# A change to a kernel

A Trainium2 kernel in raw Bass. Each change is traced through the code before it is run; then its result is given, and at the end why.

## The inputs

From the reference program:

~~~python
kernel_name = 'mk_sandwich_d1_jaxref_r4_b545b0'
~~~

The reference program's inputs, by name, type and shape:

~~~text
L0_attn_X: float32 [2, 2048, 512]
L0_attn_ln_w: float32 [512]
L0_attn_ln_b: float32 [512]
L0_attn_W_in: float32 [512, 1536]
L0_attn_b_in: float32 [1536]
L0_attn_W_out: float32 [512, 512]
L0_attn_b_out: float32 [512]
L0_ffn_gate_w: float32 [512, 8]
L0_ffn_w1: float32 [8, 512, 256]
L0_ffn_b1: float32 [8, 256]
L0_ffn_w2: float32 [8, 256, 512]
L0_ffn_b2: float32 [8, 512]
L0_ffn_shared_w1: float32 [512, 512]
L0_ffn_shared_b1: float32 [512]
L0_ffn_shared_w2: float32 [512, 512]
L0_ffn_shared_b2: float32 [512]
~~~

## The kernel

This version passes the check below. Parts that the changes do not touch are left out, as marked.

~~~python
from contextlib import ExitStack
import numpy as np
import concourse.bass as bass
from concourse import mybir
P = 128
F32 = mybir.dt.float32
F32R = mybir.dt.float32r
U32 = mybir.dt.uint32
I32 = mybir.dt.int32
AX = mybir.AxisListType
ALU = mybir.AluOpType
ACT = mybir.ActivationFunctionType
EPS = 1e-5
THETA = 10000.0
KB = 1024
EARLY = (1, 3, 5, 6, 7)
def sandwich_kernel(nc, X, ln_w, ln_b, W_in, b_in, W_out, b_out, gate_w, w1, b1, w2, b2,
                    sw1, sb1, sw2, sb2, b_q, rope_tok, rope_feat, identity, before, bias_parts,
                    out):
    B, S, D = X.shape
    E, _, H = w1.shape
    SH = sw1.shape[1]
    N = B * S
    KD, KH, KS = D // P, H // P, SH // P
    GT = 4
    G = GT * P
    NG = N // G
    GB = NG // B
    NT = N // P
    R = P
    NRT = 2 * NT + E
    PRE = NRT - 2
    NX = 4
# ... lines 34 to 63 stand in the diff
            t = nc.alloc_sbuf_tensor_at(name, shape, dt, offset=base + kept[0])
            n = 4
            for s in shape[1:]:
                n *= s
            kept[0] += (n + 31) // 32 * 32
            assert kept[0] <= int(207.8 * KB), kept[0]
            return t
        def sem(name):
# ... lines 72 to 77 stand in the diff
        half, ones = keep("half", [P, 8]), keep("ones", [P, 1])
        bst, mv = keep("bst", [P, GT, 6]), keep("mv", [P, NG, GT, 2])
        vp, rs, nm = keep("vp", [P, 2, GT]), keep("rs", [P, NG, 2, GT]), keep("nm", [P, NG, GT])
        ssq, rn = [keep(f"ssq{i}", [P, 1]) for i in range(2)], [keep(f"rn{i}", [P, 1]) for i in range(2)]
        acol = keep("acol", [P, B, KD])
        zst, zmv = keep("zst", [P, GT, 6]), keep("zmv", [P, GT, 2])
        zv, zr, znm = keep("zv", [P, GT]), keep("zr", [P, GT]), keep("znm", [P, NG, GT])
# ... lines 85 to 98 stand in the diff
        h_lo = [at(f"h_lo{i}", 56 + 16 * i, [P, KD, G], F32R) for i in range(2)]
        xg = [at(f"xg{i}", 80 + 8 * i, [P, GT, D]) for i in range(2)]
# ... lines 101 to 122 left out
        lgt = at("lgt", 104, [P, G])
        gwp = at("gwp", 106, [P, KD, P], F32R)
        n_hi, n_lo = at("n_hi", 160, [P, KD, G], F32R), at("n_lo", 168, [P, KD, G], F32R)
# ... lines 126 to 134 stand in the diff
        hot_q = [at(f"hot_q{i}", 135 + HT * P * 4 / KB * i, [P, HT, P], F32R) for i in range(2)]
        hot_a = [at(f"hot_a{i}", 139 + HT * NRT * 4 / KB * i, [P, HT, NRT], F32R) for i in range(2)]
        zero_q, zero_a = at("zero_q", 141.25, [P, P], F32R), at("zero_a", 141.75, [P, 2 * IDW], F32R)
        at_f = at("at_f", 142.375, [P, NT, 2])
        tiles, tiles_to, base_e, one_e = (at(n, 142.625 + i / 32, [P, E]) for i, n in enumerate(
            ("tiles", "tiles_to", "base_e", "one_e")))
        a_f, q_f = (at(n, 142.75 + i / 4, [P, 2, NT]) for i, n in enumerate(("a_f", "q_f")))
        slot_i, a_i, q_i = (at(n, 143.25 + i / 4, [P, 2, NT], I32) for i, n in enumerate(("slot_i", "a_i", "q_i")))
        slot_f, owner_f = at("slot_f", 134, [P, 2, NT]), at("owner_f", 129, [P, NRT])
# ... lines 144 to 170 stand in the diff
        gl, sp_, o_ = bank[2], bank[3:5], bank[5:8]
        rank_ps, ids_ps = bank[2], bank[0]
        xt_ps, th_ps, h_ps, oe_ps = bank[0:2], (bank[2], bank[7]), bank[3:5], bank[5:7]
        def q_use(g, m):
            return KD * g + m + (1 if g > GB else 0)
# ... lines 176 to 190 left out
        f_use = {what: n for n, what in enumerate(f_order)}
        f_buf = {n: n % 2 for n in range(len(f_order))}
# ... lines 193 to 202 stand in the diff
        w_hi_done, w_split = sem("w_hi_done"), sem("w_split")
        o_raw_in, wo_hi_done, wo_split = sem("o_raw_in"), sem("wo_hi_done"), sem("wo_split")
# ... lines 205 to 214 left out
        q_full, q_free = sem("q_full"), sem("q_free")
# ... lines 216 to 223 left out
        x2_stored, n3_stored, f_stored = [sem(f"x2_stored{i}") for i in range(2)], sem("n3_stored"), [sem(f"f_stored{i}") for i in range(2)]
# ... lines 225 to 227 left out
        s_in, s_hi_done, s_split = [sem(f"s_in{i}") for i in range(2)], sem("s_hi_done"), sem("s_split")
        s_full, s_free, hs_hi_done, hs_split = sem("s_full"), sem("s_free"), sem("hs_hi_done"), sem("hs_split")
        step, marks_ready, counts_full, exp_ready, gap_ready = (
            sem("step"), sem("marks_ready"), sem("counts_full"), sem("exp_ready"), sem("gap_ready"))
# ... lines 232 to 235 left out
        row_in, may_gather = [sem(f"row_in{i}") for i in range(NX)], sem("may_gather")
        xt_full, xt_free, x_hi_done = sem("xt_full"), sem("xt_free"), sem("x_hi_done")
        hp_full, hp_free, hc_free = sem("hp_full"), sem("hp_free"), sem("hc_free")
# ... lines 239 to 253 stand in the diff
            chunks = [W_in[k * P:(k + 1) * P, (1 + c) * D:(2 + c) * D] for c in range(2) for k in range(KD)]
            chunks += [W_in[k * P:(k + 1) * P, 0:D] for k in range(KD)]
# ... lines 256 to 316 left out
            def load_s(i, lo):
                sp.dma_start(lo[:, :, :].rearrange("p k h -> p (k h)").bitcast(F32), ws_dram[i]).then_inc(s_in[i], 16)
            sp.wait_ge(q_stored[0], 16 * NG // 2)
            sp.wait_ge(q_full, q_use(NG - 2, KD - 1) + 1)
            load_q(0)
            sp.wait_ge(q_rotated, NG)
            sp.wait_ge(q_free, 2 + q_use(NG - 1, KD - 1) + 1)
# ... lines 324 to 326 left out
            sp.wait_ge(q_full, q_use(NG - 1, KD - 1) + 1)
# ... lines 328 to 330 left out
            def store_f(g, j):
                n = f_use[g, j]
                sp.wait_ge(o_free, 3 + o_use["o", g, j] + 1)
                sp.dma_start(f_tiles[GT * g + j], fo[f_buf[n]][:, :]).then_inc(f_stored[f_buf[n]], 16)
            for s in range(NG):
# ... lines 336 to 341 stand in the diff
                    store_f(g, 1)
                sp.wait_ge(x2_ready, GT * (s + 1))
                sp.dma_start(out_groups[s], z[s % 2][:, :, :]).then_inc(x2_stored[s % 2], 16)
# ... lines 345 to 352 left out
                sp.dma_start(n3_groups[s], n3[:, :, :]).then_inc(n3_stored, 16)
            def load_expert(e):
                for i in range(2):
# ... lines 356 to 361 stand in the diff
            load_expert(5)
            sp.wait_ge(n3_ready, GT * NG)
            sp.dma_start(n3_groups[s], n3[:, :, :]).then_inc(n3_stored, 16)
# ... lines 365 to 372 left out
            sp.wait_ge(s_full, h_use(7, KS - 1) + 1)
# ... lines 374 to 378 left out
            sp.wait_ge(f_stored[1], 16 * sum(b == 1 for b in f_buf.values()))
            sp.wait_ge(t2_full, t2_use(s, KD) + 1)
            load_expert(6)
            store_f(7, 2)
# ... lines 383 to 425 stand in the diff
                c, k = (n // KD, n % KD)
# ... lines 427 to 430 left out
                dst = wkv_hi[:, c, k, :] if c < 2 else wq_hi[:, k, :]
                act.activation(dst, stage[n][:, :], ACT.Copy).then_inc(w_hi_done, 1)
            def front_split(f, u):
                for k in range(KD):
# ... lines 435 to 438 left out
                    act.activation(hb[k % 2][:, :], tp[k % 2][:, :], ACT.Identity, bias=lnb[:, k:k + 1],
                                   scale=lnw[:, k:k + 1]).then_inc(tp_free, 1)
                    if k == 0 and f >= 2:
                        act.wait_ge(q_full, q_use(f - 2, KD - 1) + 1)
# ... lines 443 to 494 left out
            def first_norm(g, js):
                act.wait_ge(nm_ready, g + 1)
                act.wait_ge(x_in[g % 2], 16 * (NG // 2 + g // 2 + 1))
                for j in js:
                    if g >= 1:
                        act.wait_ge(o_free, 3 + o_use["y", g - 1, j] + 1)
                    act.activation(n1[:, j, :], xg[g % 2][:, j, :], ACT.Identity, bias=nm[:, g, j:j + 1],
                                   scale=rs[:, g, 1, j:j + 1]).then_inc(n1_raw, 1)
# ... lines 503 to 516 left out
            def norm_x2(g):
# ... lines 518 to 521 left out
                for j in range(GT):
                    act.activation(n3[:, j, :], z[g % 2][:, j, :], ACT.Identity, bias=xnm[:, j:j + 1],
                                   scale=xr_[:, j:j + 1]).then_inc(n3_ready, 1)
# ... lines 525 to 543 left out
            for s in range(NG):
# ... lines 545 to 556 left out
                what, g = fill.get(s, (None, None))
# ... lines 558 to 579 left out
            act.activation(gd[:, :], gd[:, :], ACT.Exp).then_inc(exp_ready, 1)
# ... lines 581 to 585 left out
            def x_hi_part(i, u):
                act.wait_ge(xt_full, i + 1)
                act.activation(x_hi[u][:, :], xt_ps[u][:, :], ACT.Copy).then_inc(x_hi_done, 1)
            def gelu_e(i, u):
                act.wait_ge(hc_free, i + 1)
                act.activation(hg[u][:, :], hc[u][:, :], ACT.Gelu).then_inc(hp_free, 1)
# ... lines 592 to 607 stand in the diff
                if n >= 2:
                    act.wait_ge(hc_split, n - 1)
                act.activation(hsc[m % 2][:, :], sp_[m % 2][:, :], ACT.Gelu, bias=sb1c[:, m:m + 1]).then_inc(sc_free, 1)
                if m == 0 and i > 0:
                    act.wait_ge(fc_full, GT * i)
                act.wait_ge(sc_free, 2 + n + 1)
                act.activation(hc_hi[:, m, :], hsc[m % 2][:, :], ACT.Copy).then_inc(hc_hi_done, 1)
# ... lines 615 to 654 stand in the diff
            def done(ins):
                count[0] += 1
                ins.then_inc(step, 1)
                dve.wait_ge(step, count[0])
            def bc(ap, shape):
                return ap.to_broadcast(shape)
            def by_expert(ap):
                return bc(ap.rearrange("p (e o) -> p e o", o=1), [P, E, NT])
            def lo_part(n):
                c, k = (n // KD, n % KD)
                hi, lo = (wkv_hi[:, c, k, :], wkv_lo[:, c, k, :]) if c < 2 else (wq_hi[:, k, :], wq_lo[:, k, :])
                dve.wait_ge(w_hi_done, n + 1)
                dve.tensor_tensor(lo, stage[n][:, :], hi.bitcast(F32), ALU.subtract).then_inc(w_split, 1)
# ... lines 668 to 836 left out
            def f_out(g, j):
                n, o = f_use[g, j], o_use["o", g, j]
                u = f_buf[n]
                before_it = sum(f_buf[i] == u for i in range(n))
                if before_it:
                    dve.wait_ge(f_stored[u], 16 * before_it)
# ... lines 843 to 848 stand in the diff
                z_tile(s, 1)
# ... lines 850 to 871 left out
            def expert_lo(es):
                for e in es:
                    for i in range(2):
                        dve.wait_ge(we_hi_done, 2 * w_order.index(e) + i + 1)
                        lo = we[:, e, 2 * i + 1, :]
# ... lines 877 to 929 left out
            done(dve.tensor_tensor(owner_cmp[:, :, :], bc(iota_a[:, :].rearrange("p (a o) -> p a o", o=1), [P, NRT, E]),
                                   bc(tiles_to[:, :].rearrange("p (o e) -> p o e", o=1), [P, NRT, E]), ALU.is_ge))
# ... lines 932 to 937 stand in the diff
            def per_tile(x, w):
                return bc(x.rearrange("p (o w) -> p o w", o=1), [P, HT, w])
            dve.sem_inc(hot_used, 2)
            for b in range(2 * NT // HT):
# ... lines 942 to 949 left out
                if b in (4, 7, 10, 13):
# ... lines 951 to 970 stand in the diff
            def x_lo_part(i, u):
# ... lines 972 to 974 left out
            def h_out(i, u, e):
# ... lines 976 to 979 left out
                dve.tensor_tensor(hc[u][:, :], h_ps[u][:, 0:H], row, ALU.add).then_inc(hc_free, 1)
# ... lines 981 to 984 left out
            def o_out(i, u, e):
                if i >= NRO:
                    dve.wait_ge(r_stored[i % NRO], 16 * (i // NRO))
                dve.wait_ge(oe_full, i + 1)
# ... lines 989 to 1007 left out
            def nc_lo_parts(i):
                for k in range(KD):
                    dve.wait_ge(nc_hi_done, KD * i + k + 1)
                    dve.tensor_tensor(nc_lo[:, k, :], tp[k % 2][:, :], nc_hi[:, k, :].bitcast(F32), ALU.subtract)\
                       .then_inc(tc_free, 1)
            def hc_lo_part(i, m):
# ... lines 1014 to 1075 stand in the diff
            def front_rs(f):
                pool.wait_ge(var_ready, f + 1)
                pool.tensor_tensor(rs[:, f, :, :], vp[:, :, :], half[:, 0:2 * GT].rearrange("p (c t) -> p c t", c=2),
                                   ALU.pow).then_inc(rs_ready, 1)
# ... lines 1080 to 1085 left out
            def rnorm(g, j):
                pool.wait_ge(ssq_ready, GT * g + j + 1)
                pool.tensor_tensor(rn[j % 2][:, :], ssq[j % 2][:, :], half[:, 0:1], ALU.pow).then_inc(rn_ready, 1)
# ... lines 1089 to 1147 left out
            def split_s(i, hi, lo):
                for h in range(2):
                    pool.wait_ge(s_hi_done, 2 * (1 - i) + h + 1)
# ... lines 1151 to 1156 left out
            for s in range(NG):
# ... lines 1158 to 1163 left out
                if s == 0:
                    split_s(1, s2_hi, s2_lo)
# ... lines 1166 to 1208 stand in the diff
                for j in range(GT):
                    last = pe.transpose(dst[:, j * P:(j + 1) * P], src[:, j, k * P:(k + 1) * P], ident[:, :])
                return last
# ... lines 1212 to 1217 left out
            def turn(f):
                pe.wait_ge(h_normed, f + 1)
                for k in range(KD):
                    n = KD * f + k
                    pe.wait_ge(tp_free, n + 1)
                    transposes(tp[n % 2], hn, k).then_inc(tp_full, 1)
# ... lines 1224 to 1305 left out
            def shared_h(g, m):
# ... lines 1307 to 1312 left out
                dst = sp_[n % 2][:, :]
# ... lines 1314 to 1325 left out
            for s in range(NG):
# ... lines 1327 to 1334 left out
                what, g = fill.get(s, (None, None))
# ... lines 1336 to 1396 left out
            def o_of(i, u, e):
# ... lines 1398 to 1404 left out
                last.then_inc(oe_full, 1)
# ... lines 1406 to 1420 left out
                o_of(i - 1, 1 - u, e_before)
# ... lines 1422 to 1431 stand in the diff
                    n = KS * i + m
                    pe.wait_ge(sc_free, n + 1)
# ... lines 1434 to 1439 left out
            def late_o(i):
                pe.wait_ge(hc_split, KS * (i + 1))
                for j in range(GT):
                    n = GT * i + j
                    pe.wait_ge(fc_free, n + 1)
                    c = slice(j * P, (j + 1) * P)
                    product(oe_ps[n % 2][:, :], lambda k: hc_hi[:, k, c], lambda k: hc_lo[:, k, c],
                            lambda k: c2_hi[:, k, :], lambda k: c2_lo[:, k, :]).then_inc(fc_full, 1)
            pe.wait_ge(xt_free, NRT)
# ... lines 1449 to 1470 left out
def kernel(**inputs):
# ... lines 1472 to 1475 left out
    Bn, S, D = a["L0_attn_X"].shape
# ... lines 1477 to 1491 left out
    E = a["L0_ffn_b2"].shape[0]
# ... lines 1493 to 1504 left out
~~~

## The check

Each version is built for the chip and then run in the instruction-level simulator with its race detector on. The run must end, and the outputs must be finite and agree with the reference within bounds. A version can fail by a data race, a semaphore race, a deadlock, NaN or inf, wrong values, a read of memory that it has not written, or a refusal by the build. The simulator fills memory that was never written with NaN and refuses most reads of bytes that still belong to an earlier tile.

## Change 1, to the kernel above

~~~diff
--- before.py
+++ after.py
@@ -34,30 +34,31 @@
     HT = 4
     NRO = 3
     IDW = NRT + 8
+    NW = D + 2
     assert D == 4 * P and G == 512 and SH == D and H == 2 * P and E == 8 and NG == 8 and GB == 4
     LATE = tuple(g for g in range(NG) if g not in EARLY)
     def grouped(ap):
         return ap.rearrange("(g t p) d -> g p t d", p=P, t=GT)
     x_groups = grouped(X.rearrange("b s d -> (b s) d"))
     out_groups = grouped(out.rearrange("b s d -> (b s) d"))
+    out_tiles = out.rearrange("b s d -> (b s) d").rearrange("(t p) d -> t p d", p=P)
     def dram(name, shape):
         return nc.dram_tensor(name, shape, F32, kind="Internal").ap()
-    n3_dram, f_dram = dram("n3_scratch", (N, D)), dram("f_scratch", (N, D))
+    n3_dram, f_dram = dram("n3_scratch", (N, NW)), dram("f_scratch", (N + 4 * P, D))
     q_dram = dram("q_scratch", (NG, P, KD * G))
-    r_dram = dram("routed_scratch", (2 * N + NRT, D))
-    r_groups = [grouped(r_dram[c * N:(c + 1) * N, :]) for c in range(2)]
     we_dram = dram("expert_scratch", (E, 2, P, KD * H))
     ws_dram = dram("shared_scratch", (2, P, KD * SH))
     b2_dram = dram("b2_scratch", (E, D))
-    n3_groups = grouped(n3_dram)
-    f_tiles = f_dram.rearrange("(t p) d -> t p d", p=P)
-    f_groups = grouped(f_dram)
+    n3_groups = grouped(n3_dram[:, 0:D])
+    gates_out = n3_dram[:, D:NW].rearrange("(t p) c -> p t c", p=P)
+    f_tiles = f_dram[0:N, :].rearrange("(t p) d -> t p d", p=P)
+    f_groups = grouped(f_dram[0:N, :])
     tok_groups = grouped(rope_tok)
     feat_groups = rope_feat.rearrange("c p (g t) -> g p c t", t=G)
     ctx = ExitStack()
     with ctx:
         base = (nc.sbuf_base + 31) // 32 * 32
-        kept = [200 * KB]
+        kept = [int(200.125 * KB)]
         def at(name, kb, shape, dt=F32):
             return nc.alloc_sbuf_tensor_at(name, shape, dt, offset=base + int(kb * KB))
         def keep(name, shape, dt=F32):
@@ -72,6 +73,7 @@
             return ctx.enter_context(nc.semaphore(name))
         bank = [ctx.enter_context(nc.psum_tensor(f"bank{i}", [P, 512], F32)) for i in range(8)]
         ident = keep("ident", [P, P])
+        upper_at = kept[0]
         upper, ones_f = keep("upper", [P, P]), keep("ones_f", [P, P])
         pick = keep("pick", [P, E])
         lnw, lnb, bq, sb1c = (keep(n, [P, KD]) for n in ("lnw", "lnb", "bq", "sb1c"))
@@ -85,14 +87,22 @@
         xst, xmv = keep("xst", [P, GT, 6]), keep("xmv", [P, GT, 2])
         xv, xr_, xnm = keep("xv", [P, GT]), keep("xr_", [P, GT]), keep("xnm", [P, GT])
         gw = keep("gw", [P, KD, E])
+        lg_at = kept[0]
         lg = keep("lg", [P, GT, E])
         mx, mi = keep("mx", [P, GT, 8]), keep("mi", [P, GT, 8], U32)
+        tops_at = kept[0]
         tops, top_at = keep("tops", [P, NT, 2]), keep("top_at", [P, NT, 2], U32)
-        picked = keep("picked", [P, 2, NT])
+        picked = keep("picked", [P, NT, 2])
         owner, ids, dst = keep("owner", [P, NRT], I32), keep("ids", [P, NRT], U32), keep("dst", [P, NRT], U32)
-        iota_e, iota_a, iota_q = keep("iota_e", [P, E]), keep("iota_a", [P, NRT]), keep("iota_q", [P, P])
+        iota_e, iota_a = keep("iota_e", [P, E]), keep("iota_a", [P, NRT])
+        iota_q_at = kept[0]
+        iota_q = keep("iota_q", [P, P])
         iota_c, token = keep("iota_c", [P, NT]), keep("token", [P, NT])
         gd = keep("gd", [P, NT])
+        spare = nc.alloc_sbuf_tensor_at("spare", [P, NRT], F32, offset=base + upper_at)
+        second = nc.alloc_sbuf_tensor_at("second", [P, NRT], F32, offset=base + lg_at)
+        gate_of = nc.alloc_sbuf_tensor_at("gate_of", [P, NRT], F32, offset=base + tops_at)
+        prior = nc.alloc_sbuf_tensor_at("prior", [P, NRT], I32, offset=base + iota_q_at)
         wkv_hi, wkv_lo = at("wkv_hi", 0, [P, 2, KD, D], F32R), at("wkv_lo", 16, [P, 2, KD, D], F32R)
         wq_hi, wq_lo = at("wq_hi", 32, [P, KD, D], F32R), at("wq_lo", 40, [P, KD, D], F32R)
         h_hi = [at(f"h_hi{i}", 48 + 16 * i, [P, KD, G], F32R) for i in range(2)]
@@ -126,9 +136,10 @@
         s1_hi, s1_lo = at("s1_hi", 112, [P, KD, SH], F32R), at("s1_lo", 120, [P, KD, SH], F32R)
         s2_hi, s2_lo = at("s2_hi", 144, [P, KS, D], F32R), at("s2_lo", 152, [P, KS, D], F32R)
         NHS = 3
-        hs = [at(f"hs{i}", 176 + 2 * i, [P, G]) for i in range(NHS)]
-        hs_hi, hs_lo = at("hs_hi", 182, [P, KS, G], F32R), at("hs_lo", 190, [P, KS, G], F32R)
-        fo = [at("fo0", 198, [P, D]), at("fo1", 110, [P, D])]
+        hs = [at(f"hs{i}", 176.125 + 2 * i, [P, G]) for i in range(NHS)]
+        hs_hi, hs_lo = at("hs_hi", 182.125, [P, KS, G], F32R), at("hs_lo", 190.125, [P, KS, G], F32R)
+        fo = [at("fo0", 198.125, [P, D]), at("fo1", 110, [P, D])]
+        zero_d = at("zero_d", 72, [P, D])
         m1, m2, ms, upto, total, slot, mk = (at(n, 128 + i, [P, E, NT]) for i, n in enumerate(
             ("m1", "m2", "ms", "upto", "total", "slot", "mk")))
         owner_cmp = at("owner_cmp", 130, [P, NRT, E])
@@ -144,27 +155,24 @@
         id_c, id_sum, id_add = at("id_c", 128, [P, 2, NRT]), at("id_sum", 128.5625, [P, NRT]), at("id_add", 129.5, [P, NRT])
         we = at("we", 0, [P, E, 4, KD * H], F32R)
         b2b = at("b2b", 144, [P, E, D])
-        xr = [at(f"xr{i}", 160 + 2 * i, [P, D]) for i in range(NX)]
-        b1b = at("b1b", 168, [P, E, H])
-        x_hi, x_lo = ([at(f"{n}{i}", kb_ + 2 * i, [P, D], F32R) for i in range(2)] for n, kb_ in (("x_hi", 176), ("x_lo", 180)))
-        hg = [at(f"hg{i}", 184 + i, [P, H]) for i in range(2)]
-        hc = [at(f"hc{i}", 186 + i, [P, H]) for i in range(2)]
-        g_hi, g_lo = ([at(f"{n}{i}", kb_ + i, [P, H], F32R) for i in range(2)] for n, kb_ in (("g_hi", 188), ("g_lo", 190)))
-        ro = [at(f"ro{i}", 192 + 2 * i, [P, D]) for i in range(NRO)]
-        NR = 3
-        r1, r2 = ([at(f"{n}_{i}", kb_ + 8 * i, [P, GT, D]) for i in range(NR)] for n, kb_ in (("r1", 0), ("r2", 24)))
-        fsh = [at(f"fsh{i}", 48 + 8 * i, [P, GT, D]) for i in range(2)]
-        n3c = [at(f"n3c{i}", 64 + 8 * i, [P, GT, D]) for i in range(2)]
+        xr = [at(f"xr{i}", 160 + 2.03125 * i, [P, NW]) for i in range(NX)]
+        b1b = at("b1b", 168.125, [P, E, H])
+        x_hi, x_lo = ([at(f"{n}{i}", kb_ + 2 * i, [P, D], F32R) for i in range(2)] for n, kb_ in (("x_hi", 176.125), ("x_lo", 180.125)))
+        hg = [at(f"hg{i}", 184.125 + i, [P, H]) for i in range(2)]
+        hc = [at(f"hc{i}", 186.125 + i, [P, H]) for i in range(2)]
+        g_hi, g_lo = ([at(f"{n}{i}", kb_ + i, [P, H], F32R) for i in range(2)] for n, kb_ in (("g_hi", 188.125), ("g_lo", 190.125)))
+        ro = [at(f"ro{i}", 192.125 + 2 * i, [P, D]) for i in range(NRO)]
+        f = [at(f"f{g}", 8 * g, [P, GT, D]) for g in range(NG)]
+        n3c = [at(f"n3c{i}", kb_, [P, GT, D]) for i, kb_ in enumerate((128, 64, 72))]
         nc_hi, nc_lo = at("nc_hi", 80, [P, KD, G], F32R), at("nc_lo", 88, [P, KD, G], F32R)
         c1_hi, c1_lo = at("c1_hi", 96, [P, KD, SH], F32R), at("c1_lo", 104, [P, KD, SH], F32R)
         c2_hi, c2_lo = at("c2_hi", 112, [P, KS, D], F32R), at("c2_lo", 120, [P, KS, D], F32R)
-        c_raw = [at(f"c_raw{i}", 128 + 8 * i, [P, KD, SH]) for i in range(2)]
+        c_raw = [at(f"c_raw{i}", kb_, [P, KD, SH]) for i, kb_ in enumerate((136, 164))]
         hsc = [at(f"hsc{i}", 144 + 2 * i, [P, G]) for i in range(2)]
         hc_hi, hc_lo = at("hc_hi", 148, [P, KS, G], F32R), at("hc_lo", 156, [P, KS, G], F32R)
-        f = [at(f"f{i}", 164 + 8 * i, [P, GT, D]) for i in range(2)]
-        y = [at(f"y{i}", 180 + 8 * i, [P, GT, D]) for i in range(2)]
-        fst, fmv = at("fst", 196, [P, GT, 6]), at("fmv", 196.25, [P, GT, 2])
-        fv, fr, fnm = (at(n, 196.5 + i / 32, [P, GT]) for i, n in enumerate(("fv", "fr", "fnm")))
+        fst, fmv = at("fst", 192.125, [P, NT, 6]), at("fmv", 193, [P, NT, 2])
+        fr, fnm = at("fr", 193.25, [P, NT]), at("fnm", 193.5, [P, NT])
+        fv = at("fv", 193.75, [P, NT])
         tp = bank[0:2]
         NB_KV = 4
         kv_ps, q_ps = bank[2:6], bank[6:8]
@@ -193,10 +201,32 @@
         f_buf[len(f_order) - 1] = 0
         def h_use(g, m):
             return KS * h_order.index(g) + m
+        assert len(LATE) == 3
+        e_tiles = [(g, j) for g in EARLY for j in range(GT)]
+        places = [(what, i, m) for i in range(len(LATE)) for what in ("h", "o") for m in range(GT)]
+        def beside(counts):
+            upto = [sum(counts[:n]) for n in range(len(counts) + 1)]
+            assert upto[-1] == len(e_tiles)
+            return {what: e_tiles[upto[n]:upto[n + 1]] for n, what in enumerate(places)}
+        measured = beside((0, 0, 0, 2, 1, 1, 1, 1, 2, 2, 2, 2, 0, 0, 0, 0, 2, 2, 1, 1, 0, 0, 0, 0))
+        normed_in = beside((0, 0, 0, 0, 0, 0, 1, 1, 1, 1, 1, 1, 2, 2, 1, 1, 0, 1, 1, 1, 2, 2, 1, 0))
+        runs = {(what, i, m): [[(LATE[i], m)]] * (what == "o") + [[(g, c) for c in range(GT)] for g, j in measured[what, i, m]
+                                                                  if j == GT - 1] for what, i, m in places}
+        fv_order = [run for what in places for run in runs[what]]
+        fv_use = {run[0]: n for n, run in enumerate(fv_order)}
+        fnm_order = [tile for run in fv_order for tile in run]
+        fnm_use = {tile: n for n, tile in enumerate(fnm_order)}
+        y_of, tile_before = {}, []
+        for what, i, m in places:
+            y_of[what, i, m] = tile_before + normed_in[what, i, m]
+            tile_before = [(LATE[i], m)] if what == "o" else []
+        y_order = [tile for what in places for tile in y_of[what]] + tile_before
+        y_use = {tile: n for n, tile in enumerate(y_order)}
+        f_loads = (EARLY[0], LATE[0], EARLY[1], EARLY[2], LATE[1], EARLY[3], LATE[2], EARLY[4])
         w_order = (3, 4, 0, 5, 1, 2, 7, 6)
         front_in, consts_in, late_in, rows_in = sem("front_in"), sem("consts_in"), sem("late_in"), sem("rows_in")
         consts_set, iotas_set = sem("consts_set"), sem("iotas_set")
-        HALF_SET, ONES_SET, PICK_SET, GATE_ZERO, ZEROS_SET = range(1, 6)
+        HALF_SET, ONES_SET, PICK_SET, GATE_ZERO, F_ZERO, ZEROS_SET = range(1, 7)
         x_in = [sem(f"x_in{i}") for i in range(2)]
         rt_in, rf_in = [sem(f"rt_in{i}") for i in range(2)], [sem(f"rf_in{i}") for i in range(2)]
         raw_in = [sem(f"raw_in{i}") for i in range(KD + 2)]
@@ -239,15 +269,15 @@
         th_full, th_free, g_hi_done = sem("th_full"), sem("th_free"), sem("g_hi_done")
         oe_full, oe_free = sem("oe_full"), sem("oe_free")
         r_stored, dst_ready = [sem(f"r_stored{i}") for i in range(NRO)], sem("dst_ready")
+        zero_stored, gates_ready, gates_stored = sem("zero_stored"), sem("gates_ready"), sem("gates_stored")
+        gate_ready, r_gated, r_landed = sem("gate_ready"), sem("r_gated"), sem("r_landed")
         c_split = sem("c_split")
-        n3c_in, fsh_in = ([sem(f"{n}{i}") for i in range(2)] for n in ("n3c_in", "fsh_in"))
-        got = [sem(f"got{i}") for i in range(NR)]
+        n3c_in, f_in = [sem(f"n3c_in{i}") for i in range(len(LATE))], [sem(f"f_in{i}") for i in range(NG // 2)]
         tc_full, tc_free, nc_hi_done = sem("tc_full"), sem("tc_free"), sem("nc_hi_done")
         sc_full, sc_free, hc_hi_done, hc_split = sem("sc_full"), sem("sc_free"), sem("hc_hi_done"), sem("hc_split")
-        fc_full, fc_free, f_done = sem("fc_full"), sem("fc_free"), sem("f_done")
-        fv_ready, fr_ready, fnm_ready, y_normed = (
-            sem(n) for n in ("fv_ready", "fr_ready", "fnm_ready", "y_normed"))
-        stored = [sem(f"stored{i}") for i in range(2)]
+        fc_full, fc_free = sem("fc_full"), sem("fc_free")
+        fv_ready, fr_ready, fnm_ready = sem("fv_ready"), sem("fr_ready"), sem("fnm_ready")
+        y_normed, stored = sem("y_normed"), sem("stored")
         block = ctx.enter_context(nc.Block())
         @block.sync
         def _(sp):
@@ -336,6 +366,13 @@
                 if s + 2 < NG:
                     sp.wait_ge(o_full, o_use["y", s, GT - 1] + 1)
                     load_q(s + 2)
+                if s == 2:
+                    sp.wait_ge(consts_set, F_ZERO)
+                    for g in LATE:
+                        sp.dma_start(f_groups[g], zero_d[:, :].rearrange("p (o d) -> p o d", o=1).to_broadcast([P, GT, D]))\
+                          .then_inc(zero_stored, 16)
+                    sp.dma_start(f_dram[N:N + 4 * P, :].rearrange("(t p) d -> p t d", p=P),
+                                 zero_d[:, :].rearrange("p (o d) -> p o d", o=1).to_broadcast([P, 4, D])).then_inc(zero_stored, 16)
                 late = [fill[s][1]] if s in fill and fill[s][0] == "o" else []
                 for g in late:
                     store_f(g, 0)
@@ -356,6 +393,7 @@
                     sp.dma_start(we[:, e, 2 * i + 1, :].bitcast(F32), we_dram[e, i]).then_inc(we_in[e], 16)
             s = NG - 1
             sp.wait_ge(we_copied, 16 * 2 * E)
+            sp.wait_ge(zero_stored, 16 * (len(LATE) + 1))
             load_expert(3)
             load_expert(4)
             load_expert(0)
@@ -383,43 +421,30 @@
             store_f(7, 3)
             sp.wait_ge(o_full, NO)
             sp.wait_ge(b2_stored, 16)
+            sp.wait_ge(f_stored[0], 16 * sum(b == 0 for b in f_buf.values()))
             sp.dma_start(b2b[:, :, :].rearrange("p e d -> p (e d)"), b2_dram.rearrange("e d -> (e d)").partition_broadcast(P))\
               .then_inc(bias_in[1], 16)
+            sp.wait_ge(gates_ready, 1)
+            sp.dma_start(gates_out, picked[:, :, :]).then_inc(gates_stored, 16)
+            def load_n3(i):
+                sp.dma_start(n3c[i][:, :, :], n3_groups[LATE[i]]).then_inc(n3c_in[i], 16)
+            def load_c(i):
+                sp.dma_start(c_raw[i][:, :, :].rearrange("p k h -> p (k h)"), ws_dram[i]).then_inc(s_in[i], 16)
             sp.wait_ge(dst_ready, 1)
-            for i in range(2):
-                sp.dma_start(c_raw[i][:, :, :].rearrange("p k h -> p (k h)"), ws_dram[i]).then_inc(s_in[i], 16)
-            sp.wait_ge(f_stored[0], 16 * sum(b == 0 for b in f_buf.values()))
-            def load_n3(i):
-                g = LATE[i]
-                sp.dma_start(n3c[i % 2][:, :, :], n3_groups[g]).then_inc(n3c_in[i % 2], 16)
-            def load_f(i):
-                sp.dma_start(fsh[i % 2][:, :, :], f_groups[EARLY[i]]).then_inc(fsh_in[i % 2], 16)
-            def load_r(g):
-                for c, r in ((0, r1), (1, r2)):
-                    sp.dma_start(r[g % NR][:, :, :], r_groups[c][g]).then_inc(got[g % NR], 16)
-            sp.wait_ge(oe_full, NRT - 1)
             load_n3(0)
-            load_f(0)
-            for u in range(NRO):
-                sp.wait_ge(r_stored[u], 16 * len(range(u, NRT - 1, NRO)))
-            load_r(0)
-            load_r(1)
-            load_n3(1)
-            load_f(1)
-            load_r(2)
-            for g in range(NG):
-                for i in range(2, len(LATE)):
-                    if LATE[i - 2] == g:
-                        sp.wait_ge(tc_full, KD * (i - 1))
-                        load_n3(i)
-                sp.wait_ge(f_done, GT * (g + 1))
-                if g + NR < NG:
-                    load_r(g + NR)
-                for i in range(2, len(EARLY)):
-                    if EARLY[i - 2] == g:
-                        load_f(i)
-            sp.wait_ge(stored[0], 16 * NG // 2)
-            sp.wait_ge(stored[1], 16 * NG // 2)
+            load_c(0)
+            for i in range(NRT - 1):
+                sp.wait_ge(r_stored[i % NRO], 16 * (i // NRO + 1))
+                sp.sem_inc(r_landed, 1)
+                if i == NRT - 4:
+                    sp.wait_ge(oe_full, NRT - 1)
+                    load_c(1)
+                    load_n3(1)
+            for n, g in enumerate(f_loads):
+                sp.dma_start(f[g][:, :, :], f_groups[g]).then_inc(f_in[n // 2], 16)
+                if n == 0:
+                    load_n3(2)
+            sp.wait_ge(stored, 16 * NT)
         @block.scalar
         def _(act):
             def hi_part(n):
@@ -592,16 +617,32 @@
             def g_hi_part(i, u):
                 act.wait_ge(th_full, i + 1)
                 act.activation(g_hi[u][:, :], th_ps[u][:, 0:H], ACT.Copy).then_inc(g_hi_done, 1)
+            def gate_row(i):
+                act.wait_ge(row_in[i % NX], 16 * (i // NX + 1))
+                act.wait_ge(dst_ready, 1)
+                act.activation(gate_of[:, i:i + 1], xr[i % NX][:, D + 1:D + 2], ACT.Identity, bias=xr[i % NX][:, D:D + 1],
+                               scale=second[:, i:i + 1]).then_inc(gate_ready, 1)
+            def scale_row(i):
+                act.wait_ge(oe_free, 2 + i + 1)
+                act.wait_ge(gate_ready, i + 1)
+                act.activation(ro[i % NRO][:, :], ro[i % NRO][:, :], ACT.Copy, scale=gate_of[:, i:i + 1]).then_inc(r_gated, 1)
             act.wait_ge(o_full, NO)
             x_hi_part(0, 0)
             x_hi_part(1, 1)
             gelu_e(0, 0)
+            gate_row(0)
+            gate_row(1)
             for i in range(1, PRE + 1):
                 u = i % 2
                 g_hi_part(i - 1, 1 - u)
                 x_hi_part(i + 1, 1 - u)
+                if i + 1 <= PRE:
+                    gate_row(i + 1)
+                if i >= 2:
+                    scale_row(i - 2)
                 gelu_e(i, u)
             g_hi_part(PRE, PRE % 2)
+            scale_row(PRE - 1)
             def gelu_c(i, m):
                 n = KS * i + m
                 act.wait_ge(sc_full, n + 1)
@@ -615,40 +656,33 @@
             def nc_hi_part(i, k):
                 act.wait_ge(tc_full, KD * i + k + 1)
                 act.activation(nc_hi[:, k, :], tp[k % 2][:, :], ACT.Copy).then_inc(nc_hi_done, 1)
-            def normed(g, js):
-                act.wait_ge(fnm_ready, g + 1)
-                if g >= 2:
-                    act.wait_ge(stored[g % 2], 16 * (g // 2))
-                for j in js:
-                    act.activation(y[g % 2][:, j, :], f[g % 2][:, j, :], ACT.Identity, bias=fnm[:, j:j + 1],
-                                   scale=fr[:, j:j + 1]).then_inc(y_normed, 1)
+            def normed(g, j):
+                t = GT * g + j
+                act.wait_ge(fnm_ready, fnm_use[g, j] + 1)
+                act.activation(f[g][:, j, :], f[g][:, j, :], ACT.Identity, bias=fnm[:, t:t + 1],
+                               scale=fr[:, t:t + 1]).then_inc(y_normed, 1)
             act.sem_inc(sc_free, 2)
             act.wait_ge(oe_full, NRT - 1)
-            act.wait_ge(oe_free, 2 + NRT - 1)
-            for i, hi in enumerate((c1_hi, c2_hi)):
-                act.wait_ge(s_in[i], 32)
-                for h in range(2):
-                    s = slice(2 * h, 2 * h + 2)
-                    act.activation(hi[:, s, :], c_raw[i][:, s, :], ACT.Copy).then_inc(s_hi_done, 1)
+            act.wait_ge(s_in[0], 32)
+            for h in range(2):
+                s = slice(2 * h, 2 * h + 2)
+                act.activation(c1_hi[:, s, :], c_raw[0][:, s, :], ACT.Copy).then_inc(s_hi_done, 1)
             for k in range(KD):
                 nc_hi_part(0, k)
-            for g in range(NG):
-                if g in LATE:
-                    i = LATE.index(g)
-                    gelu_c(i, 0)
-                    gelu_c(i, 1)
-                    if g > 0:
-                        normed(g - 1, (0, 1))
-                    gelu_c(i, 2)
-                    gelu_c(i, 3)
-                    if i + 1 < len(LATE):
-                        for k in range(KD):
-                            nc_hi_part(i + 1, k)
-                    if g > 0:
-                        normed(g - 1, (2, 3))
-                elif g > 0:
-                    normed(g - 1, range(GT))
-            normed(NG - 1, range(GT))
+            scale_row(PRE)
+            act.wait_ge(s_in[1], 32)
+            for h in range(2):
+                s = slice(2 * h, 2 * h + 2)
+                act.activation(c2_hi[:, s, :], c_raw[1][:, s, :], ACT.Copy).then_inc(s_hi_done, 1)
+            for what, i, m in places:
+                if what == "h":
+                    gelu_c(i, m)
+                for g, j in y_of[what, i, m]:
+                    normed(g, j)
+                if what == "h" and m == KS - 1 and i + 1 < len(LATE):
+                    for k in range(KD):
+                        nc_hi_part(i + 1, k)
+            normed(*y_order[-1])
         @block.vector
         def _(dve):
             count = [0]
@@ -843,6 +877,9 @@
                 dve.wait_ge(o_full, o + 1)
                 dve.tensor_copy(fo[u][:, :], o_[o % 3][:, :]).then_inc(o_free, 1)
             for s in range(NG):
+                if s == 1:
+                    dve.wait_ge(q_full, q_use(NG - 1, KD - 1) + 1)
+                    dve.memset(zero_d[:, :], 0.0).then_inc(consts_set, 1)
                 what, g = fill.get(s, (None, None))
                 fills = {"h": lambda m: hs_lo_part(g, m), "o": lambda j: f_out(g, j), None: lambda m: None}[what]
                 z_tile(s, 0)
@@ -932,6 +969,13 @@
             done(dve.tensor_reduce(owner_f[:, :], owner_cmp[:, :, :], AX.X, ALU.add))
             dve.tensor_scalar(owner[:, :], owner_f[:, :], float(E - 1), None, ALU.min).then_inc(owner_ready, 1)
             hs_lo_part(7, 3)
+            g1, g2 = id_c[:, 0, 0:NT], id_c[:, 1, 0:NT]
+            dve.wait_ge(exp_ready, 1)
+            done(dve.tensor_scalar(g2, gd[:, :], 1.0, None, ALU.add))
+            done(dve.reciprocal(g1, g2))
+            done(dve.tensor_tensor(g2, gd[:, :], g1, ALU.mult))
+            dve.tensor_copy(picked[:, :, 0], g1)
+            dve.tensor_tensor(picked[:, :, 1], g2, g1, ALU.subtract).then_inc(gates_ready, 1)
             expert_lo((5, 1, 2))
             def along(x, w):
                 return bc(x.rearrange("p (t o) -> p t o", o=1), [P, HT, w])
@@ -951,20 +995,18 @@
                     f_out(7, (b - 4) // 3)
                 if b == 9:
                     expert_lo((7, 6))
-            g1, g2 = picked[:, 0, :], picked[:, 1, :]
-            dve.wait_ge(exp_ready, 1)
-            done(dve.tensor_scalar(g2, gd[:, :], 1.0, None, ALU.add))
-            done(dve.reciprocal(g1, g2))
-            done(dve.tensor_tensor(g2, gd[:, :], g1, ALU.mult))
             dve.wait_ge(ids_full, 1)
             done(dve.tensor_copy(id_c[:, :, :], ids_ps[:, 0:2 * IDW].rearrange("p (c a) -> p c a", c=2)[:, :, 0:NRT]))
             done(dve.tensor_tensor(id_sum[:, :], id_c[:, 0, :], id_c[:, 1, :], ALU.add))
             dve.tensor_scalar(ids[:, :], id_sum[:, :], -1.0, 0.0, ALU.add, ALU.max).then_inc(ids_ready, 1)
-            done(dve.tensor_scalar(id_add[:, :], iota_a[:, :], float(2 * N + 1), None, ALU.add))
-            dve.scalar_tensor_tensor(id_add[:, :], id_sum[:, :], 0.0, id_add[:, :], ALU.is_equal, ALU.mult)
-            done(dve.tensor_scalar(id_c[:, 1, :], id_c[:, 1, :], 0.0, float(N), ALU.is_gt, ALU.mult))
-            done(dve.tensor_tensor(id_add[:, :], id_add[:, :], id_c[:, 1, :], ALU.add))
-            dve.scalar_tensor_tensor(dst[:, :], id_sum[:, :], -1.0, id_add[:, :], ALU.add, ALU.add).then_inc(dst_ready, 1)
+            dve.tensor_scalar(second[:, :], id_c[:, 1, :], 0.0, None, ALU.is_gt)
+            dve.wait_ge(iotas_set, 6)
+            done(dve.scalar_tensor_tensor(id_add[:, :], id_sum[:, :], 0.0, spare[:, :], ALU.is_equal, ALU.mult))
+            dve.scalar_tensor_tensor(dst[:, :], id_sum[:, :], -1.0, id_add[:, :], ALU.add, ALU.add)
+            done(dve.tensor_tensor(owner_cmp[:, :, :], owner_cmp[:, :, :],
+                                   bc(tiles[:, :].rearrange("p (o e) -> p o e", o=1), [P, NRT, E]), ALU.mult))
+            done(dve.tensor_reduce(owner_f[:, :], owner_cmp[:, :, :], AX.X, ALU.add))
+            dve.tensor_scalar(prior[:, :], owner_f[:, :], 1.0, None, ALU.add).then_inc(dst_ready, 1)
             def expert(i):
                 return dve.value_load(owner[0:1, i:i + 1], min_val=0, max_val=E - 1)
             dve.wait_ge(owner_ready, 1)
@@ -1014,62 +1056,60 @@
                 dve.wait_ge(hc_hi_done, KS * i + m + 1)
                 dve.tensor_tensor(hc_lo[:, m, :], hsc[m % 2][:, :], hc_hi[:, m, :].bitcast(F32), ALU.subtract)\
                    .then_inc(hc_split, 1)
-            def sums(g):
-                u = g % 2
-                dve.wait_ge(got[g % NR], 16 * 2 * (g // NR + 1))
-                if g >= 2:
-                    dve.wait_ge(y_normed, GT * (g - 1))
-                if g in EARLY:
-                    i = EARLY.index(g)
-                    dve.wait_ge(fsh_in[i % 2], 16 * (i // 2 + 1))
-                for j in range(GT):
-                    t = GT * g + j
-                    if g in EARLY:
-                        base_f = fsh[i % 2][:, j, :]
-                    else:
-                        n = GT * LATE.index(g) + j
-                        dve.wait_ge(fc_full, n + 1)
-                        base_f = bank[5 + n % 2][:, :]
-                    first = dve.scalar_tensor_tensor(f[u][:, j, :], r1[g % NR][:, j, :], picked[:, 0, t:t + 1], base_f,
-                                                     ALU.mult, ALU.add)
-                    if g in EARLY:
-                        done(first)
-                    else:
-                        first.then_inc(fc_free, 1)
-                        dve.wait_ge(fc_free, 2 + n + 1)
-                    dve.scalar_tensor_tensor(f[u][:, j, :], r2[g % NR][:, j, :], picked[:, 1, t:t + 1], f[u][:, j, :],
-                                             ALU.mult, ALU.add).then_inc(f_done, 1)
-                    dve.wait_ge(f_done, t + 1)
-                    last = dve.bn_stats(fst[:, j, :], f[u][:, j, :])
+            def variances(run):
+                (g, j), n = run[0], len(run)
+                t = GT * g + j
+                for i in range(n):
+                    last = dve.bn_aggr(fmv[:, t + i, :], fst[:, t + i, :])
                 done(last)
-                for j in range(GT):
-                    last = dve.bn_aggr(fmv[:, j, :], fst[:, j, :])
-                done(last)
-                dve.tensor_scalar(fv[:, :], fmv[:, :, 1], EPS, None, ALU.add).then_inc(fv_ready, 1)
-            def shift(g):
-                dve.wait_ge(fr_ready, g + 1)
-                if g >= 1:
-                    dve.wait_ge(y_normed, GT * g)
-                done(dve.scalar_tensor_tensor(fnm[:, :], fmv[:, :, 0], -1.0, fr[:, :], ALU.mult, ALU.mult))
-                dve.tensor_tensor(fnm[:, :], fnm[:, :], znm[:, g, :], ALU.add).then_inc(fnm_ready, 1)
+                dve.tensor_scalar(fv[:, t:t + n], fmv[:, t:t + n, 1], EPS, None, ALU.add).then_inc(fv_ready, 1)
+            def shifts(run):
+                (g, j), n = run[0], len(run)
+                t = GT * g + j
+                dve.wait_ge(fr_ready, fv_use[g, j] + 1)
+                done(dve.scalar_tensor_tensor(fnm[:, t:t + n], fmv[:, t:t + n, 0], -1.0, fr[:, t:t + n], ALU.mult, ALU.mult))
+                dve.tensor_tensor(fnm[:, t:t + n], fnm[:, t:t + n], znm[:, g, j:j + n], ALU.add).then_inc(fnm_ready, n)
+            def early_tile(g, j):
+                if j == 0:
+                    dve.wait_ge(f_in[f_loads.index(g) // 2], 32)
+                last = dve.bn_stats(fst[:, GT * g + j, :], f[g][:, j, :])
+                if j == GT - 1:
+                    done(last)
+                    variances([(g, c) for c in range(GT)])
+            def late_tile(i, j):
+                g, n = LATE[i], GT * i + j
+                dve.wait_ge(f_in[f_loads.index(g) // 2], 32)
+                dve.wait_ge(fc_full, n + 1)
+                dve.tensor_tensor(f[g][:, j, :], bank[5 + n % 2][:, :], f[g][:, j, :], ALU.add).then_inc(fc_free, 1)
+                dve.wait_ge(fc_free, 2 + n + 1)
+                done(dve.bn_stats(fst[:, GT * g + j, :], f[g][:, j, :]))
+                variances([(g, j)])
             dve.sem_inc(tc_free, 2)
             dve.sem_inc(fc_free, 2)
-            for i, (raw, hi, lo) in enumerate(((c_raw[0], c1_hi, c1_lo), (c_raw[1], c2_hi, c2_lo))):
-                for h in range(2):
-                    s = slice(2 * h, 2 * h + 2)
-                    dve.wait_ge(s_hi_done, 2 * 2 + 2 * i + h + 1)
-                    dve.tensor_tensor(lo[:, s, :], raw[:, s, :], hi[:, s, :].bitcast(F32), ALU.subtract).then_inc(c_split, 1)
-                if i == 0:
-                    nc_lo_parts(0)
-            for g in range(NG):
-                if g in LATE:
-                    i = LATE.index(g)
-                    for m in range(KS):
-                        hc_lo_part(i, m)
-                    if i + 1 < len(LATE):
-                        nc_lo_parts(i + 1)
-                sums(g)
-                shift(g)
+            for h in range(2):
+                s = slice(2 * h, 2 * h + 2)
+                dve.wait_ge(s_hi_done, 2 * 2 + h + 1)
+                dve.tensor_tensor(c1_lo[:, s, :], c_raw[0][:, s, :], c1_hi[:, s, :].bitcast(F32), ALU.subtract).then_inc(c_split, 1)
+            nc_lo_parts(0)
+            for h in range(2):
+                s = slice(2 * h, 2 * h + 2)
+                dve.wait_ge(s_hi_done, 3 * 2 + h + 1)
+                dve.tensor_tensor(c2_lo[:, s, :], c_raw[1][:, s, :], c2_hi[:, s, :].bitcast(F32), ALU.subtract).then_inc(c_split, 1)
+            waiting = []
+            for what, i, m in places:
+                if what == "h":
+                    hc_lo_part(i, m)
+                else:
+                    late_tile(i, m)
+                for run in waiting:
+                    shifts(run)
+                waiting = runs[what, i, m]
+                for g, j in measured[what, i, m]:
+                    early_tile(g, j)
+                if what == "h" and m == KS - 1 and i + 1 < len(LATE):
+                    nc_lo_parts(i + 1)
+            for run in waiting:
+                shifts(run)
         @block.gpsimd
         def _(pool):
             small = dict(allow_small_or_imprecise_dtypes=True)
@@ -1166,43 +1206,57 @@
                 x2_rsqrt(s)
                 if s == 0:
                     split_s(0, s1_hi, s1_lo)
+            pool.wait_ge(counts_full, 1)
+            pool.iota(spare[:, :], [[0, NRT // 4], [P, 4]], base=N + 1, channel_multiplier=1, **small).then_inc(iotas_set, 1)
             pool.wait_ge(ids_ready, 1)
             pool.wait_ge(n3_stored, 16 * NG)
+            pool.wait_ge(gates_stored, 16)
+            pool.sem_inc(r_landed, 1)
             def gather(i, u):
                 pool.sem_inc(may_gather, 1)
                 pool.indirect_dma_start(xr[u][:, :], None, n3_dram,
                                         bass.IndirectOffsetOnAxis(ids[:, i:i + 1], 0)).then_inc(row_in[u], 16)
             def scatter(i):
-                pool.wait_ge(oe_free, 2 + i + 1)
+                pool.wait_ge(r_gated, i + 1)
+                before_it = pool.value_load(prior[0:1, i:i + 1], min_val=1, max_val=NRT)
+                pool.wait_ge(r_landed, before_it)
                 pool.sem_inc(may_gather, 1)
-                pool.indirect_dma_start(r_dram, bass.IndirectOffsetOnAxis(dst[:, i:i + 1], 0), ro[i % NRO][:, :], None)\
-                    .then_inc(r_stored[i % NRO], 16)
+                pool.indirect_dma_start(f_dram, bass.IndirectOffsetOnAxis(dst[:, i:i + 1], 0), ro[i % NRO][:, :], None,
+                                        compute_op=ALU.add).then_inc(r_stored[i % NRO], 16)
             for i in range(NX):
                 gather(i, i)
             pool.wait_ge(dst_ready, 1)
+            for u in range(2):
+                pool.wait_ge(f_stored[u], 16 * sum(b == u for b in f_buf.values()))
             for i in range(NRT - 1):
                 if i + NX < NRT:
                     pool.wait_ge(xt_full, i + 1)
+                    pool.wait_ge(gate_ready, i + 1)
                     gather(i + NX, i % NX)
                 if i >= 3:
                     scatter(i - 3)
             for i in range(NRT - 4, NRT - 1):
                 scatter(i)
-            def finish(g):
-                u = g % 2
-                pool.wait_ge(fv_ready, g + 1)
-                pool.wait_ge(y_normed, GT * g)
-                pool.tensor_tensor(fr[:, :], fv[:, :], half[:, 0:GT], ALU.pow).then_inc(fr_ready, 1)
-            def add_to_out(g):
-                u = g % 2
-                pool.wait_ge(y_normed, GT * (g + 1))
-                pool.sem_inc(may_gather, 1)
-                pool.dma_start(out_groups[g], y[u][:, :, :], accum_op=ALU.add).then_inc(stored[u], 16)
             pool.wait_ge(x2_stored[0], 16 * NG // 2)
             pool.wait_ge(x2_stored[1], 16 * NG // 2)
-            for g in range(NG):
-                finish(g)
-                add_to_out(g)
+            def roots(run):
+                (g, j), n = run[0], len(run)
+                t = GT * g + j
+                pool.wait_ge(fv_ready, fv_use[g, j] + 1)
+                pool.tensor_tensor(fr[:, t:t + n], fv[:, t:t + n], half[:, 0:n], ALU.pow).then_inc(fr_ready, 1)
+            def add_to_out(g, j):
+                pool.wait_ge(y_normed, y_use[g, j] + 1)
+                pool.sem_inc(may_gather, 1)
+                pool.dma_start(out_tiles[GT * g + j], f[g][:, j, :], accum_op=ALU.add).then_inc(stored, 16)
+            normed_before = []
+            for what in places:
+                for run in runs[what]:
+                    roots(run)
+                for g, j in normed_before:
+                    add_to_out(g, j)
+                normed_before = y_of[what]
+            for g, j in normed_before + y_order[-1:]:
+                add_to_out(g, j)
         @block.tensor
         def _(pe):
             def transposes(dst, src, k):
@@ -1422,10 +1476,10 @@
             h_turn(PRE, PRE % 2)
             o_of(PRE, PRE % 2, e)
             def late_turn(i):
-                pe.wait_ge(n3c_in[i % 2], 16 * (i // 2 + 1))
+                pe.wait_ge(n3c_in[i], 16)
                 for k in range(KD):
                     pe.wait_ge(tc_free, KD * i + k + 1)
-                    transposes(tp[k % 2], n3c[i % 2], k).then_inc(tc_full, 1)
+                    transposes(tp[k % 2], n3c[i], k).then_inc(tc_full, 1)
             def late_h(i):
                 pe.wait_ge(tc_free, 2 + KD * (i + 1))
                 for m in range(KS):
~~~

### Trace

1. The diff, hunk by hunk.
 - Top: `NW = 514`; `n3_dram` gets 2 more columns, `f_dram` 512 more rows; `r_dram` is gone; `kept` starts at 200.125 KiB.
 - Keeps: `spare`, `second`, `gate_of`, `prior` alias `upper`, `lg`, `tops`, `iota_q`; `picked` becomes `[P, NT, 2]`.
 - Buffers: shifts of 0.125 KiB, `zero_d` at 72, wider `xr`, eight `f`, three `n3c`, moved `c_raw` and `fst..fv`.
 - Tables `measured`, `normed_in`, `runs`, `y_of`; constant `F_ZERO`; new semaphores.
 - SP: zero stores, gates store, `r_landed` loop, `f` loads.
 - ACT: `gate_row`, `scale_row`, `normed` in place.
 - DVE: `zero_d` memset, early gates, `second`/`dst`/`prior`, new tail.
 - Pool: `spare` iota, accumulating scatter, per-tile `add_to_out`.
 - PE: `late_turn` on three buffers.

2. Constants: N=4096, NT=32, NRT=72, PRE=70. Keeps in bytes: ident/upper/ones_f 1536, pick and four vectors 160, half to nm 832, ssq to acol 160, zst to znm 320, xst to xnm 224, gw to mi 512, tops/top_at/picked 768, owner/ids/dst 864, iotas/token/gd 1216. Total 6592. The room is 207.8−200.125 KiB = 7859 bytes. It fits.

3. Do the shifted tensors collide? `xr` slots are 2080 bytes for 2056 used and end at 168.125; `b1b` ends at 176.125, `x_lo` 184.125, `hc` 188.125, `g_lo` 192.125, `ro` 198.125. `hs_lo` ends at 198.125 and `fo0` at 200.125. Disjoint.

4. Aliases. `spare` (288 of 512 bytes) is written after `counts_full`. `second` covers `lg`, `mx` and 32 bytes of `mi`; `gate_of` covers `tops` and 32 bytes of `top_at`. They are written after the ids product, which needs `hot_ready` from DVE work issued after the marks and the `gd` subtract, so the router values are consumed. `prior` over `iota_q` is written after `ids_full`. `iotas_set` reaches 6 with five old iotas and the new one.

5. `zero_d` lies in `h_lo1` (72–80). The memset waits `q_full` of group 7, its last PE reader. SP waits `consts_set` 5, and `load_expert` waits `zero_stored` 64 = 16·4. The writers of GATE_ZERO and ZEROS_SET are in left-out lines, so nothing is concluded from them.

6. Gates. g1 = 1/(1+exp), the second column is g2−g1. `gate_row` gives `second*(g2-g1)+g1`, which is right for both choices. The two writes of `picked` are on DVE's in-order queue, and the second carries `gates_ready`. Pool gathers only after `gates_stored` and `n3_stored`, so columns 512 and 513 are written first. DVE's `exp_ready` wait is now earlier; ACT's preceding lines are partly left out.

7. Does `owner_cmp` survive until `prior`? It spans 130–132.25. `id_c` ends at 128.5625, `id_sum` at 128.84, `id_add` at 129.78, and the hot tiles start at 135. It does. `tiles` at 142.625 is above `zero_a`, and the load over it waits for `dst_ready`, on the `prior` write. `prior` is 1 + the sum of tiles of finished experts, that is 1 + the first tile of this expert.

8. Accumulating scatter. The Trainium skill's DMA page says duplicates within one accumulating scatter lose additions, and overlapping accumulates need a completion wait. Inside one expert the tokens are unique. Between experts, scatter i waits `r_landed >= 1 + first tile`; Pool's own increment gives the 1, and SP adds one per tile in order after `r_stored`. Padding gives −1+4097+128c+p = 4096+128c+p, at most 4607, inside 4608 rows. Tail tiles i and i+4 share rows: `o_out(i+3)` waits for tile i's store, and DVE reaches `o_out(i+4)` afterwards, so tile i has landed. The last padded real tile is covered by `prior` of the tail. Late groups and padding start at zero, early ones from `store_f`; Pool waits both `f_stored`, and `zero_stored` reaches it through SP's wait ahead of the gates store.

9. Can the `r_landed` loop deadlock? At i=68 SP waits `oe_full` 71. That needs `o_out(68)`, which needs the store of tile 65, not 69 or 70. `scale_row(70)` comes after `nc_hi_part(0)`, which needs `load_c(0)`, `load_n3(0)` and DVE's `nc_lo_parts(0)`; none waits for scatter 70. `r_landed` has two incrementers, but SP's first needs scatter 0, issued after Pool's increment.

10. ACT: `gate_row(i)` waits its row; `gather(i+4)` waits both `xt_full` and `gate_ready` of i, so slot reuse is ordered. `gate_of` is waited through `gate_ready`. `scale_row(i-2)` trails `o_out`, and `scatter` waits `r_gated`, covering ro.

11. Late reuse. `load_c(1)` at 164–172 overlays `xr` and `b1b`; `oe_full` 71 follows `g_hi_part(70)`, which ACT issues after `gate_row(70)` and `x_hi_part(71)`, so rows 70 and 71 are consumed. `n3c1` at 64 is in `we`, also finished. `f` 0–64 and `n3c2` at 72 load after all stores. `fst..fv` (192.125–193.875) overlay `ro0`, last used by tile 69; `f_in` follows its store. `load_n3(0)` is now earlier: group 0's n3 store finished before SP's `n3_ready` 32 wait, because one `n3` buffer serves all groups, though ACT's wait on it is in left-out lines. The gates store may be in flight beside that load, but it touches columns 512–513 and the load 0–511.

12. Tables. `measured` sums to 2+4+8+0+6+0=20; `normed_in` to 0+2+4+6+3+5=20. Group runs end at places 5, 8, 10, 16, 19, with shifts at 6, 9, 11, 17, 20. Their first norms are at 6, 10, 13, 17, 20, never before the shift. On an h place ACT gelus before norming, and DVE does `hc_lo_part` before shifting, so neither blocks. Pool issues `roots(n)` before adds of n−1. `fv_use`, `fnm_use` and `y_use` follow the issue orders.

13. Tail counts. `f_in` pairs (1,0), (3,5), (2,6), (4,7) each reach 32. `s_hi_done` goes 4 to 6 to 8, matching waits 5, 6, 7, 8. `bn_stats`, `bn_aggr` and the in-place add each have a wait before the dependent read. `stored` ends at 512 = 16·32. `n3c_in[i]` gets 16 once. `x2_stored` precedes every `add_to_out`.

14. Operands: Pool touches only SBUF and DRAM; DVE reads one PSUM input in `late_tile`. The accumulate DMAs are issued from Pool, as the Trainium skill's DMA page requires.

15. No printed line yields a certain fault. The riskiest access is the overlapping accumulate scatter, closed by `pool.wait_ge(r_landed, before_it)` and the `r_stored` wait in `o_out`. Remaining doubt lies in the left-out `consts_set` writers, ACT's lines before the exponential, and column-disjoint traffic in `n3_dram`. The forecast is a pass.

Verdict before the run: it passes the check (chance of passing: 75 in 100).

### Result

The version passed the check. It also gave the right result on a Trainium2 chip.

## Why change 1 passed

A near version deadlocked:

~~~text
DeadlockException: Deadlock detected!
simulate(): machine quiescent with 22 timeline(s) still parked — deadlock:
  core 0 I-19670: parked on SemWait { wait: SyncWait { sync_type: semaphore, id: 234, ant_name: Some("n3c_in0"), wait_mode: sem_ge_imm, wait_value: Some(32), wait_reg: None }, receive_overhead_ns: 12 }
  core 0 I-19849: parked on SemWait { wait: SyncWait { sync_type: semaphore, id: 254, ant_name: Some("stored"), wait_mode: sem_ge_imm, wait_value: Some(512), wait_reg: None }, receive_overhead_ns: 0 }
[cut]
~~~

From that version to this one:

~~~diff
--- before.py
+++ after.py
@@ -1477,8 +1477,8 @@
             o_of(PRE, PRE % 2, e)
             def late_turn(i):
-                pe.wait_ge(n3c_in[i % 2], 16 * (i // 2 + 1))
+                pe.wait_ge(n3c_in[i], 16)
                 for k in range(KD):
                     pe.wait_ge(tc_free, KD * i + k + 1)
-                    transposes(tp[k % 2], n3c[i % 2], k).then_inc(tc_full, 1)
+                    transposes(tp[k % 2], n3c[i], k).then_inc(tc_full, 1)
             def late_h(i):
                 pe.wait_ge(tc_free, 2 + KD * (i + 1))
~~~

The easiest place to break was the handover of the late inputs. LATE has three groups. SP now issues `load_n3(0)`, `load_n3(1)` and `load_n3(2)`, each filling its own `n3c[i]` and adding 16 to its own `n3c_in[i]`, once. `late_turn` agrees: `pe.wait_ge(n3c_in[i], 16)`, then `transposes(tp[k % 2], n3c[i], k)`.

The near version kept the two-slot form `pe.wait_ge(n3c_in[i % 2], 16 * (i // 2 + 1))`. For i=2 that is `n3c_in[0] >= 32`, but the semaphore stops at 16. The message names this wait: `n3c_in0`, `wait_value: Some(32)`. The third late group never starts, so its tiles are never normed or added. The other printed wait, `stored` at 512 = 16·32, is SP's final wait and a consequence. Before the change the old form was right, because `load_n3(2)` reused `n3c[0]` and raised `n3c_in[0]` to 32.

The rule comes from the code: a wait must name the semaphore, and a count, that its producer really reaches. The stale index also chose `n3c[0]` as the transpose source for i=2. With only the wait corrected, that would turn group 0's rows again; not run.

The trace in hindsight. The forecast was right. Step 13 came nearest to the deciding point with "`n3c_in[i]` gets 16 once", but it gave only the producer's side and never set it against the `late_turn` wait or its source `n3c[i]`. Step 15 named the accumulating scatter as the riskiest access; its ordering closes in steps 8 and 9, but the near version failed elsewhere. Steps 5, 6 and 11 rested partly on left-out lines: the `consts_set` writers, ACT's lines before the exponential, and ACT's wait on the single `n3` buffer. The simulator run settles these for the check. The chip run gave the right result, which does not prove every ordering.

To carry over. When a ring of two buffers becomes one buffer per item, recompute each consumer's semaphore index, wait value and buffer index for the last item against what the loader now increments and fills.
